# A change to a kernel

A Trainium2 kernel in raw Bass. Each change is traced through the code before it is run; then its result is given, and at the end why.

## The inputs

From the reference program:

~~~python
kernel_name = 'mk_decoder_postln_d1_seqx_r8_4e7def'
~~~

The reference program's inputs, by name, type and shape:

~~~text
x: float32 [128, 64, 128]
ctx_1024: float32 [128, 64, 128]
L0_attn_Wq: float32 [128, 128]
L0_attn_bq: float32 [128]
L0_attn_Wk: float32 [128, 128]
L0_attn_bk: float32 [128]
L0_attn_Wv: float32 [128, 128]
L0_attn_bv: float32 [128]
L0_attn_Wg: float32 [128, 128]
L0_attn_bg: float32 [128]
L0_attn_Wo: float32 [128, 128]
L0_attn_bo: float32 [128]
L0_attn_gamma: float32 [128]
L0_attn_beta: float32 [128]
L0_xattn_wq_w: float32 [128, 128]
L0_xattn_wq_b: float32 [128]
L0_xattn_wk_w: float32 [128, 128]
L0_xattn_wk_b: float32 [128]
L0_xattn_wv_w: float32 [128, 128]
L0_xattn_wv_b: float32 [128]
L0_xattn_wo_w: float32 [128, 128]
L0_xattn_wo_b: float32 [128]
L0_ffn_w_qkv: float32 [128, 384]
L0_ffn_w_o: float32 [128, 128]
L0_ffn_g1: float32 [128]
L0_ffn_b1: float32 [128]
L0_ffn_wg: float32 [128, 8]
L0_ffn_w1: float32 [8, 128, 512]
L0_ffn_bb1: float32 [8, 512]
L0_ffn_w2: float32 [8, 512, 128]
L0_ffn_bb2: float32 [8, 128]
L0_ffn_g2: float32 [128]
L0_ffn_b2: float32 [128]
~~~

## The kernel

This version passes the check below. Parts that the changes do not touch are left out, as marked.

~~~python
from contextlib import ExitStack
import numpy as np
import concourse.bass as bass
from concourse import mybir
F32 = mybir.dt.float32
F16 = mybir.dt.float16
BF16 = mybir.dt.bfloat16
U32 = mybir.dt.uint32
ALU = mybir.AluOpType
ACT = mybir.ActivationFunctionType
AX_X = mybir.AxisListType.X
P = 128
S = 64
H = 16
DH = 8
GT = 4
GW = GT * P
EPS = 1e-5
SCALE = DH ** -0.5
E_N = 8
F_N = 512
FC = F_N // P
KINDS = ("ret", "cross", "self")
RW = P + 2
REGION = 66
SPARE = E_N - 1
TRASH = 2 * (E_N + SPARE) * P
COLS = ["a_bq", "a_bk", "a_bg", "a_gamma", "a_beta", "x_bq", "x_bk", "x_bv", "ones_row", "k_zero",
        *(f"slot{i}" for i in range(8))]
ROWS = ["a_bv", "a_bo", "x_bo", "g1", "b1", "g2", "b2"]
HEAD_ROWS = np.array([(8 * (p // 64) + p % 8) * DH + p // 8 % 8 for p in range(P)])
def shape_constants():
    ident = np.eye(P, dtype=np.float32)
# ... lines 34 to 42 left out
def routing_constants(tiles):
    f = np.float32
    p = np.arange(P)[:, None]
    ids = TRASH + 2 * (np.arange(tiles)[None] * P + p)
# ... lines 47 to 49 left out
    return {"const_ids": ids.astype(f), "const_tri": np.triu(np.ones((P, P), f), 1),
            "const_rev": (E_N - np.arange(E_N, dtype=f))[None], "const_steps": np.arange(tiles, dtype=f)[None] * P,
            "const_blocks": np.arange(2 * tiles + E_N, dtype=f)[None],
            "const_region": np.tile(np.arange(E_N, dtype=f) * REGION * P, 2 * GT)[None], "const_pads": pads,
            "const_rows": np.arange(1, 2 * tiles + E_N, dtype=f)[None] * P}
# ... lines 55 to 57 left out
    def of(self, i):
        return self.sems[i % len(self.sems)]
    def __call__(self, i):
        return self.sems[i % len(self.sems)], max(i // len(self.sems) + 1, 0) * self.inc
def build(nc, x, ctxt, wmats, cols, rows, const_ident, const_masks, const_ids, const_tri, const_rev, const_steps, const_blocks, const_region, const_pads, const_rows, wg, w1, bb1t, w2, bb2, out):
    T_N = x.shape[0] * x.shape[1]
    NT = T_N // P
    NG = NT // GT
    pe, dve, act, pool, sp = nc.tensor, nc.vector, nc.scalar, nc.gpsimd, nc.sync
    ctx = ExitStack()
    in_ctx = [ctx]
    def sb(name, shape, dt=F32):
        return in_ctx[-1].enter_context(nc.sbuf_tensor(name, shape, dt))
    def sems(name, n):
        return [ctx.enter_context(nc.semaphore(f"{name}{r}")) for r in range(n)]
    def count(name, inc=1, turns=1):
        return Count(sems(name, turns), inc)
    xf = x.rearrange("b s d -> (b s) d")
    ctxf = ctxt.rearrange("b s d -> (b s) d")
    outf = out.rearrange("b s d -> (b s) d")
    ident = sb("ident", [P, P])
    ident16 = sb("ident16", [P, P], F16)
    row = sb("row", [P, len(ROWS), P])
    wg_sb = sb("wg_sb", [P, E_N])
    MT = 4
    NS = NT // MT
    U = 2 * NT
    NBLK = U + E_N - 1
    WW = 2 * F_N + FC + P
    W1, W2, B1, B2 = 0, F_N, 2 * F_N, 2 * F_N + FC
    buf = nc.dram_tensor("block_rows", ((E_N * REGION + 1 + SPARE) * P, RW), F32).ap()
    ydst = nc.dram_tensor("expert_rows", (TRASH + 2 * T_N, P), F32).ap()
    wx = sb("wx", [P, E_N, WW])
    ids = sb("ids", [P, NT])
    tri = sb("tri", [P, P])
    rev = sb("rev", [P, E_N])
    steps128 = sb("steps128", [P, NT])
    blocks_row = sb("blocks_row", [P, NBLK + 1])
    rows_at = sb("rows_at", [1, NBLK])
# ... lines 97 to 103 left out
    xs = sb("xs", [P, NT, RW])
# ... lines 105 to 111 left out
    masks_f = sb("masks_f", [P, 3 * S])
    masks_b = sb("masks_b", [P, 2, S], BF16)
    decay, mask_t, mask_s = masks_f[:, 0:S], masks_b[:, 0, :], masks_b[:, 1, :]
    W = sb("W", [P, wmats.shape[0], P])
    col = sb("col", [P, len(COLS)])
    region = sb("region", [1, 2 * GT * E_N])
# ... lines 118 to 141 left out
    st, mv, ve, rstd, nmr = ([[sb(f"{n_}{j}{p}", [P, GT, w_]) for p in range(2)] for j in range(2)]
                             for n_, w_ in (("st", 6), ("mv", 2), ("ve", 1), ("rstd", 1), ("nmr", 1)))
    in_ctx[0] = ctx
    bank = ctx.enter_context(nc.psum_tensor("bank", [P, 8, 512], F32))
# ... lines 146 to 153 stand in the diff
    l_K = count("l_K", 6 * 16, 2)
    l_M = count("l_M", 2 * 16, 2)
    l_x2 = count("l_x2", 16, 4)
    l_rows = count("l_rows", 2 * GT * 16, 2)
    f_xT, f_cT, f_G, f_Q, f_K, f_V, f_mT, f_OT, f_out = (count(f"f_{n}") for n in
                                                         ("xT", "cT", "G", "Q", "K", "V", "mT", "OT", "out"))
# ... lines 160 to 168 stand in the diff
    f_rd, f_O = count("f_rd"), count("f_O")
    def barrier():
        for e in (pe, dve, act, sp):
# ... lines 172 to 186 stand in the diff
        flat = b.ap() if len(b.shape) == 2 else b[tuple([slice(None)] * len(b.shape))].rearrange(f"p {letters} -> p ({letters})")
        engine = (pool, dve)[settings % 2]
        engine.memset(flat, 1.0 if b in Vh else 0.0).then_inc(s_set, 1)
        settings += 1
    pool.memset(minus_half[:, :], -0.5).then_inc(s_set, 1)
    pool.memset(onesb[:, :], 1.0).then_inc(s_set, 1)
# ... lines 193 to 199 stand in the diff
        flat = Kst[p][:, :, :].rearrange("p j t -> p (j t)")
        dve.tensor_scalar(flat, flat, ones_k, None, ALU.add).then_inc(s_set, 1)
    dve.tensor_copy(ident16[:, :], ident[:, :]).then_inc(s_set, 1)
# ... lines 203 to 226 stand in the diff
    END = TILES + 30
    def kind(g):
        return KINDS[g // NG]
    def column(name):
        return col[:, COLS.index(name):COLS.index(name) + 1]
    def brow(name):
        return row[:, ROWS.index(name), :].unsqueeze(1).broadcast_to([P, GT, P])
    def weights_of(g):
        w0 = {"ret": 0, "cross": 5, "self": 9}[kind(g)]
        return {n: W[:, w0 + j, :] for j, n in enumerate("QKVOG") if n != "G" or kind(g) == "ret"}
    def tiles_of(g):
        return xs[:, g % NG * GT:(g % NG + 1) * GT, 0:P]
    def group_rows(ap, g):
        return ap.rearrange("(q t p) d -> q p t d", t=GT, p=P)[g % NG]
    def upper(n):
        return P32[n % 2][:, :].bitcast(BF16)[:, 1::2]
    def softmaxed(g):
        return g - NG
    def routed(g):
        return g - 2 * NG
    def last(g):
# ... lines 248 to 255 stand in the diff
    def sp_stack(g):
        sp.wait_ge(*f_T(GT * (g - 2) + GT - 1))
        sp.wait_ge(*f_ql(g))
        for i in range(2):
            for term, q in enumerate((qh, qh, ql)):
                sp.dma_start(Qz[g % 2][2 * term + i:P:8, i, :, :], q[g % 2][i:P:2, :]).then_inc(l_Q.of(g), 16)
        sp.wait_ge(*f_kl(g))
        for i in range(2):
            for term, k in enumerate((kh, kl, kh)):
                sp.dma_start(Kst[g % 2][2 * term + i:P:8, :, :], k[g % 2][i:P:2, :]).then_inc(l_K.of(g), 16)
    def sp_maxima(g):
        m = softmaxed(g)
        sp.wait_ge(*f_T(GT * (g - 2) + GT - 1))
        sp.wait_ge(*f_mTs(m))
        for i in range(2):
            sp.dma_start(Qz[g % 2][6 + i:P:64, i, :, :], mT[m % 2][8 * i:8 * i + 8, :]).then_inc(l_M.of(m), 16)
    def sp_store(g):
        if kind(g) == "cross":
            sp.wait_ge(*f_y(g))
            sp.dma_start(group_rows(x2, g), tiles_of(g)).then_inc(l_x2.of(g - NG), 16)
    def sp_slot(s):
        g, k = s // GT, s % GT
        if k == 0:
            if begun(g + 1) and kind(g + 1) == "cross":
# ... lines 280 to 289 stand in the diff
            pe.wait_ge(*f_qh(g))
            pe.wait_ge(*f_Kz(softmaxed(g)))
        pe.wait_ge(*f_max(m - 1))
        causal = kind(g) == "self"
        if causal:
            for r in range(2):
                pe.matmul(bank[:, S_BANK + r, :], identb[:, :], mask_s.unsqueeze(1).broadcast_to([P, 8, S]), start=True, stop=False)
        for b in range(2):
            at = t * P + b * S
            for r in range(2):
                i = pe.matmul(bank[64 * b:64 * b + 64, S_BANK + r, :], qh[g % 2][64 * r:64 * r + 64, at:at + S],
                              Kz[g % 2][64 * r:64 * r + 64, :, at:at + S], start=not causal, stop=True)
# ... lines 302 to 307 stand in the diff
            if kind(g) != "ret":
                pe.wait_ge(*l_M(softmaxed(g)))
        pe.wait_ge(*f_P(n - 1))
        causal = kind(g) == "self"
        if causal:
            for r in range(2):
                pe.matmul(bank[:, T_BANK + r, :], identb[:, :], mask_t.unsqueeze(1).broadcast_to([P, 8, S]), start=True, stop=False)
# ... lines 315 to 323 left out
    def pe_sums(n):
# ... lines 325 to 331 left out
        up, lo = upper(n), Plo[n % 2]
# ... lines 333 to 346 left out
    def pe_first(g, k):
        w = weights_of(g)
        source = cT if kind(g) == "cross" else xT
        if k == 0:
            pe.wait_ge(*f_ql(g - 1))
            if kind(g) == "ret":
                pe.wait_ge(*l_x(g))
            else:
                pe.wait_ge(*f_y(g - NG))
# ... lines 356 to 361 stand in the diff
                pe.wait_ge(*l_c(g - NG))
                pe_turn(bankA, cg[g % 2]).then_inc(f_cT.of(g - NG), 1)
        if k == 2:
            if kind(g) == "ret":
                pe.wait_ge(*f_gate(g))
            if kind(g) == "cross":
                pe.wait_ge(*f_cTs(g - NG))
            if kind(g) == "self" and last(g - 6):
# ... lines 370 to 374 left out
    def pe_turn_rows(i):
# ... lines 376 to 382 left out
        pe_turn(bankA, tiles_of(i)).then_inc(f_hT.of(i), 1)
# ... lines 384 to 464 left out
    def act_first(g, k):
# ... lines 466 to 471 left out
        if k == 1 and kd == "ret":
            act.wait_ge(*f_OTg(g - 5))
            act.wait_ge(*f_G(g))
            act.activation(gate[g % 5][:, :], bankA, ACT.Sigmoid, bias=column("a_bg")).then_inc(f_gate.of(g), 1)
        if k == 1 and kd == "cross":
            act.wait_ge(*f_cT(g - NG))
            act.copy(cT[g % 2][:, :], bankA).then_inc(f_cTs.of(g - NG), 1)
        if k == 2:
            act.wait_ge(*l_K(g - 2))
            act.wait_ge(*f_K(g))
            act.activation(kh[g % 2][:, :], bankA, ACT.Identity,
                           bias=column({"ret": "a_bk", "cross": "x_bk", "self": "k_zero"}[kd])).then_inc(f_kh.of(g), 1)
        if k == 3:
# ... lines 485 to 488 left out
            act.activation(qh[g % 2][:, :], bankA, ACT.Identity,
                           bias=column({"ret": "a_bq", "cross": "x_bq", "self": "k_zero"}[kd])).then_inc(f_qh.of(g), 1)
    def act_key_blocks(g, slots):
        m = softmaxed(g)
        if m >= 2:
            act.wait_ge(*f_S(GT * (m - 2) + GT - 1))
        act.wait_ge(*f_kh(g))
        for slot in slots:
# ... lines 497 to 502 stand in the diff
            v = V32[:, :]
        else:
            act.wait_ge(*f_V(g))
            v = bankB
# ... lines 507 to 513 left out
    def act_turned(g):
        act.wait_ge(*f_out(g - 2))
        act.wait_ge(*f_OT(g))
        if kind(g) == "ret":
            act.activation(OT[g % 2][:, :], bankB, ACT.Identity, bias=column("a_beta"), scale=column("a_gamma")).then_inc(f_OTs.of(g), 1)
        else:
            act.activation(OT[g % 2][:, :], bankB, ACT.Identity,
                           bias=column("x_bv" if kind(g) == "cross" else "k_zero")).then_inc(f_OTs.of(g), 1)
# ... lines 522 to 525 left out
    def act_weights(n):
        act.wait_ge(*f_T(n))
        act.wait_ge(*f_PV(n - 2))
        act.activation(P32[n % 2][:, :], bank[:, T_BANK:T_BANK + 2, :].rearrange("p r n -> p (r n)"), ACT.Exp,
                       scale=SCALE).then_inc(f_P.of(n), 1)
    def act_normalise(j, g, v):
        act.wait_ge(*f_nm[j](g))
        for t in range(GT):
            i = act.activation(v[:, t, :], v[:, t, :], ACT.Identity, bias=nmr[j][g % 2][:, t, :], scale=rstd[j][g % 2][:, t, :])
        return i
    def act_slot(s):
# ... lines 537 to 543 left out
        if k == 1 and last(g - 6):
            act_turned_rows(routed(g - 6))
        if begun(g):
            act_first(g, k)
        if NG * GT <= s - LT < TILES:
            act_weights(s - LT)
        if k == 2 and begun(g) and kind(g) != "ret":
            act_key_blocks(g, range(0, 4))
        if k == 3 and begun(g) and kind(g) != "ret":
# ... lines 553 to 559 stand in the diff
        pool.wait_ge(*f_PV(n - 2))
# ... lines 561 to 566 stand in the diff
        pool.tensor_tensor(nmr[j][p][:, :, 0], mv[j][p][:, :, 0], rstd[j][p][:, :, 0], ALU.mult).then_inc(f_nm[j].of(g), 1)
    def pool_dispatch(i, t):
        pool.wait_ge(s_fill, 2 * 16)
        pool.wait_ge(*f_slots(i))
        for c in range(2):
            u = 2 * t + c
            pool.indirect_dma_start(buf[:, :], bass.IndirectOffsetOnAxis(slots[i % 2][:, u:u + 1], 0), xs[:, i * GT + t, :],
                                    None).then_inc(l_rows.of(i), 16)
    def pool_slot(s):
        g, k = s // GT, s % GT
        if k == 1 and begun(g) and kind(g) != "self":
            pool.wait_ge(*f_xT(g))
            pool.tensor_tensor(tiles_of(g), tiles_of(g), brow("a_bo" if kind(g) == "ret" else "x_bo"), ALU.add).then_inc(f_xb.of(g), 1)
# ... lines 580 to 591 stand in the diff
    def dve_maxima(n):
        m = n - NG * GT
        dve.wait_ge(*f_mT(m // GT - 2))
        dve.wait_ge(*f_S(m))
        columns = mx[m // GT % 2][:, n % GT, 0:H].rearrange("p (i r j) -> p r j i", i=2, r=2)
        dve.tensor_reduce(columns, bank[:, S_BANK:S_BANK + 2, :].rearrange("p r (j i k) -> p r j i k", i=2, k=S),
                          AX_X, ALU.max, negate=True).then_inc(f_max.of(m), 1)
    def dve_low(g, ready, slots_free, low, high, bias, done):
        dve.wait_ge(*slots_free)
        dve.wait_ge(*ready(g))
        dve.scalar_tensor_tensor(out=low[g % 2][:, :], in0=bankA, scalar=column(bias), in1=high[g % 2][:, :],
                                 op0=ALU.add, op1=ALU.subtract).then_inc(done.of(g), 1)
    def dve_values(g):
        vh = Vh[g % 3][:, :, :, 0:2 * DH].rearrange("p t c e -> p (t c) e")
        v = bankB
        if kind(g) == "ret":
            dve.wait_ge(*f_V(g))
            dve.tensor_tensor(V32[:, :].rearrange("p (t d) -> p t d", d=P), bankB.rearrange("p (t d) -> p t d", d=P), brow("a_bv"),
                              ALU.add).then_inc(f_V32.of(g), 1)
# ... lines 611 to 620 left out
    def dve_results(n):
# ... lines 622 to 632 left out
        for b in range(2):
            for i2 in range(2):
                half = slice(64 * i2, 64 * i2 + 64)
# ... lines 636 to 642 left out
    def dve_scalars(j, g, v):
        p = g % 2
        dve.wait_ge(*f_nm[j](g - 2))
        for t in range(GT):
            i = dve.bn_stats(st[j][p][:, t, :], v[:, t, :])
        i.then_inc(f_st[j].of(g), 1)
        dve.wait_ge(*f_st[j](g))
# ... lines 650 to 658 stand in the diff
            dve.wait_ge(*l_x2(g - 2 * NG))
        else:
            dve.wait_ge(*f_xb(g))
        dve.tensor_tensor(tiles_of(g), bankB.rearrange("p (t d) -> p t d", d=P), tiles_of(g), ALU.add).then_inc(f_r.of(g), 1)
    def dve_affine(g):
        i = routed(g)
        dve.wait_ge(*f_y(g))
        dve.tensor_tensor(tiles_of(g), tiles_of(g), brow("g1"), ALU.mult).then_inc(f_hg.of(i), 1)
        dve.wait_ge(*f_hg(i))
# ... lines 668 to 674 stand in the diff
    def dve_router(i):
        dve.wait_ge(*f_lg(i))
        if i >= 1:
            last_ = dve.tensor_tensor(places[:, :, :], bankA[:, GT * E_N:3 * GT * E_N].rearrange("p (u e) -> p u e", e=E_N),
                                      chosen[(i - 1) % 2][:, 0:2 * GT, :], ALU.mult)
            last_.then_inc(f_spread.of(i - 1), 1)
        if i < NG:
            last_ = dve.tensor_copy(lg[:, :, :], bankA[:, 0:GT * E_N].rearrange("p (t e) -> p t e", e=E_N))
            last_.then_inc(f_lgs.of(i), 1)
        if i >= 1:
            dve.wait_ge(*l_rows(i - 3))
            dve.wait_ge(*f_spread(i - 1))
            dve.tensor_reduce(place[:, :], places[:, :, :], AX_X, ALU.add).then_inc(f_place.of(i - 1), 1)
            dve.wait_ge(*f_place(i - 1))
            dve.tensor_scalar(slots[(i - 1) % 2][:, :], place[:, :], float(P), None, ALU.add).then_inc(f_slots.of(i - 1), 1)
    def dve_choose(i, c):
        n = 3 + i * (CHOICE) + 6 * c
        tiles = slice(i * GT, (i + 1) * GT)
        src = (lg, lg2)[c]
        best = (xs[:, tiles, P + 1], r2[:, :])[c]
        mine = chosen[i % 2][:, c:2 * GT:2, :]
        dve.tensor_reduce(m12[:, c, tiles], src[:, :, :], AX_X, ALU.max).then_inc(s_choice, 1)
        dve.wait_ge(s_choice, n + 1)
        dve.tensor_tensor(eq[:, :, :], src[:, :, :], m12[:, c, tiles].unsqueeze(2).broadcast_to([P, GT, E_N]),
                          ALU.is_equal).then_inc(s_choice, 1)
        dve.wait_ge(s_choice, n + 2)
        dve.tensor_tensor(pr[:, :, :], eq[:, :, :], rev_b, ALU.mult).then_inc(s_choice, 1)
        dve.wait_ge(s_choice, n + 3)
        dve.tensor_reduce(best, pr[:, :, :], AX_X, ALU.max).then_inc(s_choice, 1)
        dve.wait_ge(s_choice, n + 4)
        dve.tensor_tensor(mine, rev_b, best.unsqueeze(2).broadcast_to([P, GT, E_N]), ALU.is_equal).then_inc(s_choice, 1)
        dve.wait_ge(s_choice, n + 5)
        if c == 0:
            dve.scalar_tensor_tensor(out=lg2[:, :, :], in0=mine, scalar=-1e30, in1=lg[:, :, :],
                                     op0=ALU.mult, op1=ALU.add).then_inc(s_choice, 1)
            dve.wait_ge(s_choice, n + 6)
        else:
            with nc.allow_low_precision(reason="counts of at most 2 * NT, which bfloat16 holds exactly"):
                dve.tensor_reduce(chosen[(i + 1) % 2][:, 2 * GT, :], chosen[i % 2][:, :, :].rearrange("p u e -> p e u"), AX_X,
                                  ALU.add).then_inc(s_choice, 1)
    def dve_slot(s):
# ... lines 716 to 720 left out
        if NG * GT <= s - LS < TILES:
            dve_maxima(s - LS)
        if k == 3 and begun(g):
            dve_low(g, f_qh, l_Q(g - 2), ql, qh, {"ret": "a_bq", "cross": "x_bq", "self": "k_zero"}[kind(g)], f_ql)
        if k == 2 and begun(g):
            dve_low(g, f_kh, l_K(g - 2), kl, kh, {"ret": "a_bk", "cross": "x_bk", "self": "k_zero"}[kind(g)], f_kl)
        if 0 <= s - LT < NG * GT:
# ... lines 728 to 737 stand in the diff
            dve_routing_constants()
        if k == 1 and last(g - 5) and s - LT - 1 < TILES:
            dve_affine(g - 5)
        if k == 1 and (last(g - 6) or last(g - 7)):
            dve_router(routed(g - 6))
        if k == 1 and last(g - 5) and s - LT - 1 >= TILES:
            dve_affine(g - 5)
        if k == 2 and last(g - 6):
# ... lines 746 to 748 left out
    s_table = ctx.enter_context(nc.semaphore("s_table"))
    s_table_pe = ctx.enter_context(nc.semaphore("s_table_pe"))
    def pe_tables():
        pe.wait_ge(s_choice, 3 + CHOICE * NG)
        pe.matmul(bank[0:E_N, 0, 0:1], chosen[NG % 2][:, 2 * GT, :], onesb[:, 0:1], start=True, stop=True).then_inc(s_table_pe, 1)
        pe.wait_ge(s_table, 3)
        pe.matmul(bank[0:E_N, 1, 0:1], tri[0:E_N, 0:E_N], n_blocks[:, :], start=True, stop=True).then_inc(s_table_pe, 1)
# ... lines 756 to 759 left out
        pe.matmul(bank[0:1, 3, 0:NBLK], less[:, :], past[:, 1:], start=False, stop=True).then_inc(s_table_pe, 1)
    def dve_tables():
        dve.wait_ge(s_table_pe, 1)
        dve.tensor_copy(cnt[:, :], bank[0:E_N, 0, 0:1]).then_inc(s_table, 1)
        dve.wait_ge(s_table, 1)
        dve.tensor_scalar(fuller[:, :], steps128[0:E_N, :], cnt[:, :], None, ALU.is_lt).then_inc(s_table, 1)
        dve.wait_ge(s_table, 2)
        dve.tensor_reduce(n_blocks[:, :], fuller[:, :], AX_X, ALU.add).then_inc(s_table, 1)
        dve.wait_ge(s_table, 3)
        dve.scalar_tensor_tensor(out=less[:, :], in0=n_blocks[:, :], scalar=-float(P), in1=cnt[:, :], op0=ALU.mult,
                                 op1=ALU.add).then_inc(s_table, 1)
        dve.tensor_scalar(step[:, :], cnt[:, :], -1.0, float(REGION * P), ALU.mult, ALU.add).then_inc(s_table, 1)
        dve.wait_ge(s_table_pe, 2)
        dve.tensor_tensor(end_block[:, :], bank[0:E_N, 1, 0:1], n_blocks[:, :], ALU.add).then_inc(s_table, 1)
        dve.wait_ge(s_table, 6)
        dve.tensor_scalar(past[:, :], blocks_row[0:E_N, :], end_block[:, :], None, ALU.is_ge).then_inc(s_table, 1)
        dve.wait_ge(s_table_pe, 3)
        dve.tensor_copy(row_of[:, :], bank[0:1, 3, 0:NBLK]).then_inc(s_table, 1)
# ... lines 778 to 789 stand in the diff
            act_slot(s)
            pool_slot(s)
            dve_slot(s)
        for i in range(NG - 4, NG):
            sp.wait_ge(*l_x2(i))
        pe_tables()
        dve_tables()
# ... lines 797 to 804 stand in the diff
        wa = sb("wa", [P, NT])
        wb = sb("wb", [P, NT])
        xrow = [sb(f"xrow{p}", [P, RW]) for p in range(4)]
        ix2 = [sb(f"ix2_{p}", [P, 1], U32) for p in range(4)]
        hTb = [sb(f"hTb{p}", [P, P]) for p in range(2)]
# ... lines 810 to 828 stand in the diff
        def act_shares():
            act.wait_ge(s_dve, 1)
            act.activation(e12[:, :], d12[:, :], ACT.Exp).then_inc(s_act, 1)
        def dve_shares():
            dve.tensor_tensor(d12[:, :], m12[:, 1, :], m12[:, 0, :], ALU.subtract).then_inc(s_dve, 1)
            dve.wait_ge(s_act, 1)
            dve.tensor_scalar(s12[:, :], e12[:, :], 1.0, None, ALU.add).then_inc(s_dve, 1)
            dve.wait_ge(s_dve, 2)
            dve.reciprocal(wa[:, :], s12[:, :]).then_inc(s_dve, 1)
            dve.wait_ge(s_dve, 3)
            dve.tensor_tensor(wb[:, :], wa[:, :], e12[:, :], ALU.mult).then_inc(s_dve, 1)
# ... lines 840 to 846 stand in the diff
            sp.wait_ge(*l_rows(i))
        order = [*range(0, NBLK, 2), *range(1, NBLK, 2)]
        b_ld = count("b_ld", 16, 4)
        b_xT, b_xTs, b_we, b_z, b_g, b_y, b_ix, b_yo = (count(n_) for n_ in
                                                        ("b_xT", "b_xTs", "b_we", "b_z", "b_g", "b_y", "b_ix", "b_yo"))
        b_sc = count("b_sc", 16, 2)
        def sp_expert(s):
            sp.wait_ge(*b_xT(s - 4))
            sp.wait_ge(*b_ix(s - 4))
            first = sp.value_load(row_of[0:1, order[s]:order[s] + 1], min_val=0, max_val=(E_N * REGION + SPARE) * P)
            sp.dma_start(xrow[s % 4][:, :], buf[bass.ds(first, P), :]).then_inc(b_ld.of(s), 16)
        def pe_expert_turn(s):
            pe.wait_ge(*b_ld(s))
            pe.wait_ge(*b_xTs(s - 2))
            pe.transpose(bank[:, s % 2, 0:P], xrow[s % 4][:, 0:P], ident[:, :]).then_inc(b_xT.of(s), 1)
# ... lines 862 to 878 left out
        def act_expert_turned(s):
            act.wait_ge(*b_z(s - 2))
            act.wait_ge(*b_xT(s))
            act.copy(hTb[s % 2][:, :], bank[:, s % 2, 0:P]).then_inc(b_xTs.of(s), 1)
        def act_expert(s):
# ... lines 884 to 886 left out
            for c in range(FC):
                i = act.activation(G[b][:, c, :], bank[:, 2 + p, c * P:(c + 1) * P], ACT.Gelu_apprx_tanh,
                                   bias=we[b][:, B1 + c:B1 + c + 1])
            i.then_inc(b_g.of(s), 1)
        def dve_expert_weights(s):
            e = dve.value_load(expert_of[0:1, order[s]:order[s] + 1], min_val=0, max_val=E_N - 1)
            dve.wait_ge(*b_yo(s - 4))
            dve.wait_ge(*b_y(s - 4))
            dve.wait_ge(*b_g(s - 4))
            dve.tensor_copy(we[s % 4][:, :], wx[:, bass.ds(e, 1), :].rearrange("p o w -> p (o w)")).then_inc(b_we.of(s), 1)
        def dve_expert_out(s):
# ... lines 898 to 900 left out
            dve.tensor_tensor(yo[p][:, :], bank[:, 4 + p, 0:P], we[b][:, B2:B2 + P], ALU.add).then_inc(b_yo.of(s), 1)
        def pool_expert_rows(s):
            pool.wait_ge(*b_ld(s))
            pool.wait_ge(*b_sc(s - 4))
            pool.tensor_scalar(ix2[s % 4][:, :], xrow[s % 4][:, P + 1:P + 2], code[:, order[s]:order[s] + 1], xrow[s % 4][:, P:P + 1],
                               ALU.is_equal, ALU.add).then_inc(b_ix.of(s), 1)
        def pool_expert_out(s):
            pool.wait_ge(*b_ix(s))
# ... lines 909 to 915 stand in the diff
                pool_expert_out(s - 3)
            if s < NBLK:
                sp_expert(s)
# ... lines 919 to 921 left out
                pool_expert_rows(s)
            if 1 <= s <= NBLK:
                pe_expert_in(s - 1)
# ... lines 925 to 1023 stand in the diff
    moe_phase(x2, outf)
    return ctx
def lay_out(inputs):
    a = {k: np.asarray(v) for k, v in inputs.items()}
    A, X, N = (lambda n: a["L0_attn_" + n]), (lambda n: a["L0_xattn_" + n]), (lambda n: a["L0_ffn_" + n])
    ident, masks, ones_row = shape_constants()
    qkv = N("w_qkv")
    wmats = np.stack([A("Wq")[:, HEAD_ROWS], A("Wk")[:, HEAD_ROWS], A("Wv"), A("Wo"), A("Wg"),
                      X("wq_w").T[:, HEAD_ROWS], X("wk_w").T[:, HEAD_ROWS], X("wv_w").T, X("wo_w").T,
                      qkv[:, 0:P][:, HEAD_ROWS], qkv[:, P:2 * P][:, HEAD_ROWS], qkv[:, 2 * P:], N("w_o")])
    cols = np.stack([A("bq")[HEAD_ROWS], A("bk")[HEAD_ROWS], A("bg"), A("gamma"), A("beta"), X("wq_b")[HEAD_ROWS], X("wk_b")[HEAD_ROWS], X("wv_b"),
                     ones_row, np.zeros(P, np.float32), *(np.arange(P) % 8 == i for i in range(8))], 1).astype(np.float32)
    rows = np.stack([A("bv"), A("bo"), X("wo_b"), N("g1"), N("b1"), N("g2"), N("b2")])
# ... lines 1037 to 1051 left out
~~~

## The check

Each version is built for the chip and then run in the instruction-level simulator with its race detector on. The run must end, and the outputs must be finite and agree with the reference within bounds. A version can fail by a data race, a semaphore race, a deadlock, NaN or inf, wrong values, a read of memory that it has not written, or a refusal by the build. The simulator fills memory that was never written with NaN and refuses most reads of bytes that still belong to an earlier tile. The race detector takes semaphore waits and drains, with what follows from them, as order. Queue order serves between TensorE's matmuls and transposes, except in the row-tile case below; on another engine it does not order a compute instruction's write after an earlier compute instruction's read, whatever the distance. It also counts as data races, when nothing orders them, two engines on one PSUM bank and 32-partition quadrant, reads included; two matmuls from different row tiles of one tiling mode into one bank and quadrant; and two Pool instructions in which different Q7 cores both read or both write the same 16 partitions, the cores being counted from each operand's start partition. A wait on an engine's compute instruction covers its earlier compute instructions. Most reads of SBUF or PSUM bytes last written under another tensor's name are refused, padding included.

## Change 1, to the kernel above

~~~diff
--- before.py
+++ after.py
@@ -146,8 +146,8 @@
     S_BANK, T_BANK, PV_BANK = 0, 2, 4
     bankA, bankB = bank[:, 6, :], bank[:, 7, :]
     x2 = nc.dram_tensor("x2_scratch", (T_N, P), F32).ap()
-    s_w, s_fill, s_ld, s_set, s_bar, s_choice = (ctx.enter_context(nc.semaphore(n)) for n in (
-        "s_w", "s_fill", "s_ld", "s_set", "s_bar", "s_choice"))
+    s_w, s_fill, s_set, s_bar, s_choice = (ctx.enter_context(nc.semaphore(n)) for n in (
+        "s_w", "s_fill", "s_set", "s_bar", "s_choice"))
     l_x = count("l_x", 16, NG)
     l_c = count("l_c", 16, 2)
     l_Q = count("l_Q", 6 * 16, 2)
@@ -160,9 +160,9 @@
     f_xTs, f_cTs, f_gate, f_qh, f_kh, f_Vh, f_mTs, f_OTs, f_On, f_y, f_Kz = (count(f"f_{n}") for n in (
         "xTs", "cTs", "gate", "qh", "kh", "Vh", "mTs", "OTs", "On", "y", "Kz"))
     f_ql, f_kl, f_V32, f_Vl, f_r = (count(f"f_{n}") for n in ("ql", "kl", "V32", "Vl", "r"))
-    f_st, f_mv, f_ve = ([count(f"f_{n}{j}") for j in range(2)] for n in ("st", "mv", "ve"))
+    f_st, f_mv = ([count(f"f_{n}{j}") for j in range(2)] for n in ("st", "mv"))
     f_xb, f_OTg = (count(f"f_{n}") for n in ("xb", "OTg"))
-    f_rs, f_nm = ([count(f"f_{n}{j}") for j in range(2)] for n in ("rs", "nm"))
+    f_ve, f_rs, f_nm = ([count(f"f_{n}{j}") for j in range(2)] for n in ("ve", "rs", "nm"))
     f_hT, f_hTs, f_lg, f_hg, f_h, f_lgs, f_spread, f_place, f_slots = (count(f"f_{n}") for n in (
         "hT", "hTs", "lg", "hg", "h", "lgs", "spread", "place", "slots"))
     f_S, f_max, f_T, f_P, f_Pl, f_PV = (count(f"f_{n}") for n in ("S", "max", "T", "P", "Pl", "PV"))
@@ -172,15 +172,23 @@
             e.drain().then_inc(s_bar, 1)
         for e in (pe, dve, act, pool, sp):
             e.wait_ge(s_bar, 4)
-    loads = 0
-    for dst, src in ((ident[:, :], const_ident), (masks_f[:, :], const_masks),
-                     (W[:, :, :], wmats.rearrange("w p n -> p w n")), (col[:, :], cols),
-                     (wg_sb[:, :], wg)):
-        sp.dma_start(dst, src).then_inc(s_ld, 16)
-        loads += 16
-    for n in range(len(ROWS)):
-        sp.dma_start(row[:, n, :], rows[n:n + 1, :].broadcast_to([P, P])).then_inc(s_ld, 16)
-        loads += 16
+    l_ident, l_first, l_col, l_row, l_masks, l_others = (ctx.enter_context(nc.semaphore(n)) for n in (
+        "l_ident", "l_first", "l_col", "l_row", "l_masks", "l_others"))
+    xg = xf.rearrange("(q t p) d -> q p t d", t=GT, p=P)
+    FIRST = 3
+    def sp_rows(q):
+        sp.dma_start(xs[:, q * GT:(q + 1) * GT, 0:P], xg[q]).then_inc(l_x.of(q), 16)
+    by_row = wmats.rearrange("w p n -> p w n")
+    sp.dma_start(ident[:, :], const_ident).then_inc(l_ident, 16)
+    sp_rows(0)
+    sp.dma_start(W[:, 0:5, :], by_row[:, 0:5, :]).then_inc(l_first, 16)
+    sp.dma_start(col[:, :], cols).then_inc(l_col, 16)
+    sp.dma_start(masks_f[:, :], const_masks).then_inc(l_masks, 16)
+    sp.dma_start(row[:, :, :], rows.unsqueeze(0).broadcast_to([P, len(ROWS), P])).then_inc(l_row, 16)
+    for q in range(1, FIRST):
+        sp_rows(q)
+    sp.dma_start(W[:, 5:, :], by_row[:, 5:, :]).then_inc(l_others, 16)
+    sp.dma_start(wg_sb[:, :], wg).then_inc(l_others, 16)
     settings = 0
     for b in [*Qz, *Kst, *mx, *Vh]:
         letters = " ".join("abc"[:len(b.shape) - 1])
@@ -193,7 +201,9 @@
     pool.memset(ones8[:, :], 1.0).then_inc(s_set, 1)
     pool.memset(chosen[0][:, 2 * GT, :], 0.0).then_inc(s_set, 1)
     settings += 4
-    dve.wait_ge(s_ld, loads)
+    dve.wait_ge(l_ident, 16)
+    dve.wait_ge(l_col, 16)
+    dve.wait_ge(l_masks, 16)
     dve.wait_ge(s_set, settings)
     ones_k = col[:, COLS.index("ones_row"):COLS.index("ones_row") + 1]
     for p in range(2):
@@ -203,24 +213,30 @@
     dve.tensor_copy(identb[:, :], ident[:, :]).then_inc(s_set, 1)
     dve.tensor_copy(masks_b[:, :, :].rearrange("p m s -> p (m s)"), masks_f[:, S:]).then_inc(s_set, 1)
     settings += 5
-    for e in (pe, act, pool, dve, sp):
-        e.wait_ge(s_ld, loads)
-        e.wait_ge(s_set, settings)
-    mixture_loads = 16 * (10 + E_N)
+    dve.wait_ge(s_set, settings)
+    dve.wait_ge(l_row, 16)
+    pool.wait_ge(s_set, settings)
+    pool.wait_ge(l_row, 16)
+    act.wait_ge(l_col, 16)
+    pe.wait_ge(l_ident, 16)
     CHOICE = 12
-    def load_mixture():
-        for dst_, src_ in ((wx[:, :, W1:W1 + F_N], w1.rearrange("e d f -> d e f")),
-                           (wx[:, :, B1:B1 + FC], bb1t.rearrange("p (e c) -> p e c", c=FC)),
-                           (wx[:, :, B2:B2 + P], bb2.rearrange("e d -> (e d)").unsqueeze(0).broadcast_to([P, E_N * P])
-                            .rearrange("p (e d) -> p e d", d=P)),
-                           (ids[:, :], const_ids), (tri[:, :], const_tri), (rows_at[:, :], const_rows), (region[:, :], const_region),
-                           (rev[:, :], const_rev.broadcast_to([P, E_N])),
-                           (steps128[:, :], const_steps.broadcast_to([P, NT])),
-                           (blocks_row[:, :], const_blocks.broadcast_to([P, NBLK + 1]))):
-            sp.dma_start(dst_, src_).then_inc(s_w, 16)
-        for e_ in range(E_N):
-            sp.dma_start(wx[:, e_, W2:W2 + F_N].rearrange("f (c d) -> f c d", d=P),
-                         w2[e_].rearrange("(c f) d -> f c d", f=P)).then_inc(s_w, 16)
+    mixture = [(wx[:, :, B1:B1 + FC], bb1t.rearrange("p (e c) -> p e c", c=FC)),
+               (wx[:, :, B2:B2 + P], bb2.rearrange("e d -> (e d)").unsqueeze(0).broadcast_to([P, E_N * P])
+                .rearrange("p (e d) -> p e d", d=P)),
+               (ids[:, :], const_ids), (tri[:, :], const_tri), (rows_at[:, :], const_rows), (region[:, :], const_region),
+               (rev[:, :], const_rev.broadcast_to([P, E_N])),
+               (steps128[:, :], const_steps.broadcast_to([P, NT])),
+               (blocks_row[:, :], const_blocks.broadcast_to([P, NBLK + 1])),
+               (wx[:, :, W1:W1 + F_N], w1.rearrange("e d f -> d e f")),
+               *((wx[:, e_, W2:W2 + F_N].rearrange("f (c d) -> f c d", d=P), w2[e_].rearrange("(c f) d -> f c d", f=P))
+                 for e_ in range(E_N))]
+    def sp_mixture(j):
+        if j < len(mixture):
+            sp.dma_start(*mixture[j]).then_inc(s_w, 16)
+        else:
+            sp.dma_start(buf[(E_N * REGION + 1) * P:, :], const_pads[E_N * P:, :]).then_inc(s_fill, 16)
+            sp.dma_start(buf[0:E_N * REGION * P, :].rearrange("(e r) w -> e r w", e=E_N)[:, 0:P, :],
+                         const_pads[0:E_N * P, :].rearrange("(e p) w -> e p w", p=P)).then_inc(s_fill, 16)
     LS, LT = 5, 10
     GROUPS = 3 * NG
     TILES = GROUPS * GT
@@ -248,8 +264,6 @@
         return 2 * NG <= g < GROUPS
     def begun(g):
         return 0 <= g < GROUPS
-    def sp_load(g):
-        sp.dma_start(tiles_of(g), group_rows(xf, g)).then_inc(l_x.of(g), 16)
     def sp_load_context(g):
         sp.wait_ge(*f_cT(g - NG - 2))
         sp.dma_start(cg[g % 2][:, :, :], group_rows(ctxf, g)).then_inc(l_c.of(g - NG), 16)
@@ -280,10 +294,16 @@
                 sp_load_context(g + 1)
         if k == 1 and begun(g - 2) and kind(g - 2) != "ret":
             sp_maxima(g - 2)
-        if k == 1 and begun(g - 5):
-            sp_store(g - 5)
+        if k == 1 and begun(g - 6):
+            sp_store(g - 6)
         if k == 2 and begun(g - 1):
+            if g == 1:
+                sp.wait_ge(s_set, settings)
             sp_stack(g - 1)
+        if k == 3 and FIRST <= g + FIRST < NG:
+            sp_rows(g + FIRST)
+        if NG <= s <= NG + len(mixture):
+            sp_mixture(s - NG)
     def pe_scores(n):
         g, t, m = n // GT, n % GT, n - NG * GT
         if t == 0:
@@ -302,6 +322,8 @@
         i.then_inc(f_S.of(m), 1)
     def pe_weights(n):
         g, t = n // GT, n % GT
+        if n == 0:
+            pe.wait_ge(s_set, settings)
         if t == 0:
             pe.wait_ge(*l_Q(g))
             pe.wait_ge(*l_K(g))
@@ -356,6 +378,8 @@
             pe_turn(bankA, tiles_of(g)).then_inc(f_xT.of(g), 1)
         if k == 1:
             pe.wait_ge(*f_xTs(g))
+            if g in (0, NG):
+                pe.wait_ge(*((l_others, 32) if g else (l_first, 16)))
             if kind(g) == "ret":
                 pe.matmul(bankA, w["G"], xT[g % 2][:, :], start=True, stop=True).then_inc(f_G.of(g), 1)
             if kind(g) == "cross":
@@ -497,6 +521,8 @@
             i = act.activation(Kz[g % 2][:, slot, :], kh[g % 2][:, :], ACT.Identity, scale=column(f"slot{slot}"))
         return i
     def act_values(g):
+        if g == 0:
+            act.wait_ge(s_set, settings)
         act.wait_ge(*f_PV(GT * (g - 3) + GT - 1))
         if kind(g) == "ret":
             act.wait_ge(*f_V32(g))
@@ -553,7 +579,9 @@
             act_key_blocks(g, range(4, 8)).then_inc(f_Kz.of(softmaxed(g)), 1)
         if k == 0 and begun(g - 4) and kind(g - 4) == "ret":
             act_normalise(0, g - 4, O[g % 2]).then_inc(f_On.of(g - 4), 1)
-        if k == 0 and begun(g - 5):
+        if k == 0 and begun(g - 6) and not last(g - 6):
+            act_normalise(1, g - 6, tiles_of(g - 6)).then_inc(f_y.of(g - 6), 1)
+        if k == 0 and last(g - 5):
             act_normalise(1, g - 5, tiles_of(g - 5)).then_inc(f_y.of(g - 5), 1)
     def pool_low(n):
         pool.wait_ge(*f_P(n))
@@ -561,6 +589,10 @@
         pool.tensor_tensor(Plo[n % 2][:, :], P32[n % 2][:, :], upper(n), ALU.subtract).then_inc(f_Pl.of(n), 1)
     def pool_rescale(j, g):
         p = g % 2
+        pool.wait_ge(*(f_On, f_y)[j](g - 2))
+        pool.wait_ge(*f_mv[j](g))
+        pool.tensor_scalar(ve[j][p][:, :, 0], mv[j][p][:, :, 1], EPS, None, ALU.add).then_inc(f_ve[j].of(g), 1)
+        pool.tensor_scalar(mv[j][p][:, :, 0], mv[j][p][:, :, 0], -1.0, None, ALU.mult)
         pool.wait_ge(*f_ve[j](g))
         pool.tensor_tensor(rstd[j][p][:, :, 0], ve[j][p][:, :, 0], minus_half[:, :], ALU.pow).then_inc(f_rs[j].of(g), 1)
         pool.wait_ge(*f_rs[j](g))
@@ -580,12 +612,14 @@
         if k == 2 and begun(g - 4) and kind(g - 4) == "ret":
             pool.wait_ge(*f_OTs(g - 4))
             pool.tensor_tensor(OT[g % 2][:, :], OT[g % 2][:, :], gate[(g - 4) % 5][:, :], ALU.mult).then_inc(f_OTg.of(g - 4), 1)
-        if k == 0 and begun(g - 4) and kind(g - 4) == "ret":
-            pool_rescale(0, g - 4)
-        if k == 0 and begun(g - 5):
+        if k == 0 and last(g - 5):
             pool_rescale(1, g - 5)
         if 0 <= s - LT < TILES:
             pool_low(s - LT)
+        if k == 3 and begun(g - 3) and kind(g - 3) == "ret":
+            pool_rescale(0, g - 3)
+        if k == 1 and begun(g - 5) and not last(g - 5):
+            pool_rescale(1, g - 5)
         i = routed((s - 2) // GT - 7)
         if 0 <= i < NG:
             pool_dispatch(i, (s - 2) % GT)
@@ -650,9 +684,6 @@
         for t in range(GT):
             i = dve.bn_aggr(mv[j][p][:, t, :], st[j][p][:, t, :])
         i.then_inc(f_mv[j].of(g), 1)
-        dve.wait_ge(*f_mv[j](g))
-        dve.tensor_scalar(ve[j][p][:, :, 0], mv[j][p][:, :, 1], EPS, None, ALU.add)
-        dve.tensor_scalar(mv[j][p][:, :, 0], mv[j][p][:, :, 0], -1.0, None, ALU.mult).then_inc(f_ve[j].of(g), 1)
     def dve_residual(g):
         dve.wait_ge(*f_out(g))
         if kind(g) == "self":
@@ -668,7 +699,7 @@
         dve.tensor_tensor(tiles_of(g), tiles_of(g), brow("b1"), ALU.add).then_inc(f_h.of(i), 1)
     rev_b = rev[:, :].unsqueeze(1).broadcast_to([P, GT, E_N])
     def dve_routing_constants():
-        dve.wait_ge(s_w, mixture_loads)
+        dve.wait_ge(s_w, 16 * len(mixture))
         dve.tensor_copy(trib[:, :], tri[:, :]).then_inc(s_choice, 1)
         dve.tensor_copy(regionb[:, :], region[:, :]).then_inc(s_choice, 1)
         dve.tensor_copy(xs[:, :, P], ids[:, :]).then_inc(s_choice, 1)
@@ -728,10 +759,13 @@
             dve_decayed(s - LT)
         if 0 <= s - LT - 1 < TILES and (s - LT - 1) % 2:
             dve_results(s - LT - 1)
-        if k == 3 and begun(g - 3) and kind(g - 3) == "ret":
+        if k == 2 and begun(g - 3) and kind(g - 3) == "ret":
             dve.wait_ge(*f_O(2 * (g - 3) + 1))
             dve_scalars(0, g - 3, O[(g - 3) % 2])
-        if k == 3 and begun(g - 4):
+        if k == 1 and begun(g - 5) and not last(g - 5):
+            dve.wait_ge(*f_r(g - 5))
+            dve_scalars(1, g - 5, tiles_of(g - 5))
+        if k == 3 and last(g - 4):
             dve.wait_ge(*f_r(g - 4))
             dve_scalars(1, g - 4, tiles_of(g - 4))
         if s == 2 * NG * GT:
@@ -778,12 +812,6 @@
         dve.tensor_scalar(expert_of[:, :], bank[:, 2, 0:NBLK], float(E_N - 1), None, ALU.min).then_inc(s_table, 1)
         dve.tensor_scalar(code[:, :], bank[:, 2, 0:NBLK], -1.0, float(E_N), ALU.mult, ALU.add).then_inc(s_table, 1)
     def attention():
-        for g in range(NG):
-            sp_load(g)
-        load_mixture()
-        sp.dma_start(buf[(E_N * REGION + 1) * P:, :], const_pads[E_N * P:, :]).then_inc(s_fill, 16)
-        sp.dma_start(buf[0:E_N * REGION * P, :].rearrange("(e r) w -> e r w", e=E_N)[:, 0:P, :],
-                     const_pads[0:E_N * P, :].rearrange("(e p) w -> e p w", p=P)).then_inc(s_fill, 16)
         for s in range(END):
             sp_slot(s)
             pe_slot(s)
@@ -797,8 +825,8 @@
         barrier()
     def moe_phase(x_src, dst):
         attention_ctx.close()
-        x_t = [sb(f"x_t{p}", [P, MT, P]) for p in range(2)]
-        y_t = [sb(f"y_t{p}", [P, MT, 2, P]) for p in range(2)]
+        x2b = sb("x2b", [P, NT, P])
+        y_t = [sb(f"y_t{p}", [P, MT, 2, P]) for p in range(3)]
         d12 = sb("d12", [P, NT])
         e12 = sb("e12", [P, NT])
         s12 = sb("s12", [P, NT])
@@ -810,19 +838,12 @@
         we = [sb(f"we{p}", [P, WW]) for p in range(4)]
         G = [sb(f"G{p}", [P, FC, P]) for p in range(4)]
         yo = [sb(f"yo{p}", [P, P]) for p in range(2)]
-        acc = [sb(f"acc{p}", [P, MT, P]) for p in range(2)]
-        t2a = [sb(f"t2a_{p}", [P, MT, P]) for p in range(2)]
-        t1 = [sb(f"t1_{p}", [P, MT, P]) for p in range(2)]
-        t2 = [sb(f"t2_{p}", [P, MT, P]) for p in range(2)]
-        t3 = [sb(f"t3_{p}", [P, MT, P]) for p in range(2)]
-        res = [sb(f"res{p}", [P, MT, P]) for p in range(2)]
-        mst = [sb(f"mst{p}", [P, MT, 6]) for p in range(4)]
-        mmv = [sb(f"mmv{p}", [P, MT, 2]) for p in range(4)]
-        mve = [sb(f"mve{p}", [P, MT]) for p in range(4)]
-        mrs = [sb(f"mrs{p}", [P, MT]) for p in range(4)]
-        nmean = [sb(f"nmean{p}", [P, MT]) for p in range(4)]
-        nmr_m = [sb(f"nmr_m{p}", [P, MT]) for p in range(4)]
-        mh4 = sb("mh4", [P, MT])
+        t1 = [sb(f"t1_{p}", [P, MT, P]) for p in range(3)]
+        t2, t3, res = ([sb(f"{n}_{p}", [P, MT, P]) for p in range(2)] for n in ("t2", "t3", "res"))
+        mst = [sb(f"mst{p}", [P, 2 * MT, 6]) for p in range(2)]
+        mmv = [sb(f"mmv{p}", [P, 2 * MT, 2]) for p in range(2)]
+        mve, mrs, nmr_m = ([sb(f"{n}{p}", [P, 2 * MT]) for p in range(2)] for n in ("mve", "mrs", "nmr_m"))
+        mh8 = sb("mh8", [P, 2 * MT])
         x_by_step = x_src.rearrange("(q t p) d -> q p t d", t=MT, p=P)
         o_by_step = dst.rearrange("(q t p) d -> q p t d", t=MT, p=P)
         s_dve, s_act = (ctx.enter_context(nc.semaphore(n)) for n in ("s_dve", "s_act"))
@@ -840,7 +861,7 @@
             dve.wait_ge(s_dve, 4)
         dve_shares()
         act_shares()
-        pool.memset(mh4[:, :], -0.5).then_inc(s_set, 1)
+        pool.memset(mh8[:, :], -0.5).then_inc(s_set, 1)
         pool.wait_ge(s_table, 10)
         sp.wait_ge(s_table, 10)
         for i in range(NG - 2, NG):
@@ -909,7 +930,19 @@
             pool.wait_ge(*b_yo(s))
             pool.indirect_dma_start(ydst[:, :], bass.IndirectOffsetOnAxis(ix2[s % 4][:, :], 0), yo[s % 2][:, :],
                                     None).then_inc(b_sc.of(s), 16)
+        x_ld = count("x_ld", 16, NS)
+        x_b = count("x_b")
+        def sp_x(q):
+            sp.dma_start(x2b[:, q * MT:(q + 1) * MT, :], x_by_step[q]).then_inc(x_ld.of(q), 16)
+        def pool_x(q):
+            x_q = x2b[:, q * MT:(q + 1) * MT, :]
+            pool.wait_ge(*x_ld(q))
+            pool.tensor_tensor(x_q, x_q, brow("b2"), ALU.add).then_inc(x_b.of(q), 1)
         for s in range(NBLK + 3):
+            if s % 8 == 0 and s // 8 < NS:
+                sp_x(s // 8)
+            if s % 8 == 6 and s // 8 < NS:
+                pool_x(s // 8)
             if s >= 3:
                 pe_expert_out(s - 3)
                 dve_expert_out(s - 3)
@@ -925,99 +958,98 @@
                 act_expert(s - 1)
         for s in range(NBLK - 2, NBLK):
             sp.wait_ge(*b_sc(s))
+        g_ld = count("g_ld", 16, 3)
         g_sto = count("g_sto", 16, 2)
-        g_ld = count("g_ld", 16, 2)
-        g_x = count("g_x", 16, 2)
-        g_half, g_acc, g_t1, g_t2a, g_t2, g_t3, g_res = (count(f"g_{n_}") for n_ in ("half", "acc", "t1", "t2a", "t2", "t3", "res"))
-        g_st, g_mv, g_ve, g_rs, g_pw = ([count(f"g_{w_}{j}") for j in range(2)] for w_ in ("st", "mv", "ve", "rs", "pw"))
+        g_h, g_half, g_acc, g_st, g_mv, g_ve, g_pw, g_rs, g_t1, g_t2, g_t3, g_res = (count(f"g_{n_}") for n_ in (
+            "h", "half", "acc", "st", "mv", "ve", "pw", "rs", "t1", "t2", "t3", "res"))
         y_by_step = ydst[TRASH:, :].rearrange("(q t p c) d -> q p t c d", t=MT, p=P, c=2)
-        def br(name):
-            return row[:, ROWS.index(name), :].unsqueeze(1).broadcast_to([P, MT, P])
+        def acc(s):
+            return bank[:, s % 4, :].rearrange("p (t d) -> p t d", d=P)
+        def halves(q):
+            return (0 if q < NS else MT), (2 * MT if q >= 3 else MT)
         def sp_combine_rows(s):
-            sp.wait_ge(*g_acc(s - 2))
-            sp.dma_start(y_t[s % 2][:, :, :, :], y_by_step[s]).then_inc(g_ld.of(s), 16)
-        def sp_combine_inputs(s):
-            sp.wait_ge(*g_t3(s - 2))
-            sp.dma_start(x_t[s % 2][:, :, :], x_by_step[s]).then_inc(g_x.of(s), 16)
+            sp.wait_ge(*g_acc(s - 3))
+            sp.dma_start(y_t[s % 3][:, :, :, :], y_by_step[s]).then_inc(g_ld.of(s), 16)
+        def sp_combine_store(s):
+            sp.wait_ge(*g_res(s))
+            sp.dma_start(o_by_step[s], res[s % 2][:, :, :]).then_inc(g_sto.of(s), 16)
+        def pe_combine(s):
+            if s == 0:
+                pe.wait_ge(*b_yo(NBLK - 1))
+            pe.wait_ge(*g_t1(s - 4))
+            pe.matmul(acc(s), ident[:, :], xs[:, s * MT:(s + 1) * MT, 0:P], start=True, stop=True).then_inc(g_h.of(s), 1)
         def dve_mix(s):
-            p = s % 2
-            dve.wait_ge(*g_t1(s - 2))
+            dve.wait_ge(*g_h(s))
             dve.wait_ge(*g_ld(s))
+            for c, share, done in ((1, wa, g_half), (0, wb, g_acc)):
+                for t in range(MT):
+                    i = dve.scalar_tensor_tensor(out=acc(s)[:, t, :], in0=y_t[s % 3][:, t, c, :], scalar=share[:, s * MT + t:s * MT + t + 1],
+                                                 in1=acc(s)[:, t, :], op0=ALU.mult, op1=ALU.add)
+                i.then_inc(done.of(s), 1)
+                dve.wait_ge(*done(s))
+        def dve_moments(q):
+            lo, hi = halves(q)
+            dve.wait_ge(*g_rs(q - 2))
+            if q >= 3:
+                dve.wait_ge(*g_t3(q - 3))
+            for u in range(lo, hi):
+                v = acc(q) if u < MT else t3[(q - 3) % 2]
+                i = dve.bn_stats(mst[q % 2][:, u, :], v[:, u % MT, :])
+            i.then_inc(g_st.of(q), 1)
+            dve.wait_ge(*g_st(q))
+            for u in range(lo, hi):
+                i = dve.bn_aggr(mmv[q % 2][:, u, :], mst[q % 2][:, u, :])
+            i.then_inc(g_mv.of(q), 1)
+        def pool_rescale_last(q):
+            lo, hi = halves(q)
+            p = q % 2
+            pool.wait_ge(*g_t1(min(q - 2, NS - 1)))
+            pool.wait_ge(*g_res(q - 5))
+            pool.wait_ge(*g_mv(q))
+            pool.tensor_scalar(mve[p][:, lo:hi], mmv[p][:, lo:hi, 1], EPS, None, ALU.add).then_inc(g_ve.of(q), 1)
+            pool.tensor_scalar(mmv[p][:, lo:hi, 0], mmv[p][:, lo:hi, 0], -1.0, None, ALU.mult)
+            pool.wait_ge(*g_ve(q))
+            pool.tensor_tensor(mrs[p][:, lo:hi], mve[p][:, lo:hi], mh8[:, lo:hi], ALU.pow).then_inc(g_pw.of(q), 1)
+            pool.wait_ge(*g_pw(q))
+            pool.tensor_tensor(nmr_m[p][:, lo:hi], mmv[p][:, lo:hi, 0], mrs[p][:, lo:hi], ALU.mult).then_inc(g_rs.of(q), 1)
+        def pool_affine(s):
+            pool.wait_ge(*g_t1(s))
+            pool.tensor_tensor(t2[s % 2][:, :, :], t1[s % 3][:, :, :], brow("g2"), ALU.mult).then_inc(g_t2.of(s), 1)
+            pool.wait_ge(*x_b(s))
+            pool.wait_ge(*g_res(s - 2))
+            pool.wait_ge(*g_t2(s))
+            pool.tensor_tensor(t3[s % 2][:, :, :], t2[s % 2][:, :, :], x2b[:, s * MT:(s + 1) * MT, :], ALU.add).then_inc(g_t3.of(s), 1)
+        def act_normed(q, j, o, v):
             for t in range(MT):
-                i = dve.scalar_tensor_tensor(out=acc[p][:, t, :], in0=y_t[p][:, t, 1, :], scalar=wa[:, s * MT + t:s * MT + t + 1],
-                                             in1=xs[:, s * MT + t, 0:P], op0=ALU.mult, op1=ALU.add)
-            i.then_inc(g_half.of(s), 1)
-            dve.wait_ge(*g_half(s))
-            for t in range(MT):
-                i = dve.scalar_tensor_tensor(out=acc[p][:, t, :], in0=y_t[p][:, t, 0, :], scalar=wb[:, s * MT + t:s * MT + t + 1],
-                                             in1=acc[p][:, t, :], op0=ALU.mult, op1=ALU.add)
-            i.then_inc(g_acc.of(s), 1)
-        def dve_last_residual(s):
-            p = s % 2
-            dve.wait_ge(*g_x(s))
-            dve.wait_ge(*g_t2(s))
-            dve.wait_ge(*g_res(s - 2))
-            dve.tensor_tensor(t3[p][:, :, :], t2[p][:, :, :], x_t[p][:, :, :], ALU.add).then_inc(g_t3.of(s), 1)
-        def dve_moments(s, j, v, ready):
-            w = 2 * j + s % 2
-            dve.wait_ge(*ready(s))
-            for t in range(MT):
-                i = dve.bn_stats(mst[w][:, t, :], v[:, t, :])
-            i.then_inc(g_st[j].of(s), 1)
-            dve.wait_ge(*g_st[j](s))
-            for t in range(MT):
-                i = dve.bn_aggr(mmv[w][:, t, :], mst[w][:, t, :])
-            i.then_inc(g_mv[j].of(s), 1)
-            dve.wait_ge(*g_rs[j](s - 2))
-            dve.wait_ge(*g_mv[j](s))
-            dve.tensor_scalar(mve[w][:, :], mmv[w][:, :, 1], EPS, None, ALU.add)
-            dve.tensor_scalar(nmean[w][:, :], mmv[w][:, :, 0], -1.0, None, ALU.mult).then_inc(g_ve[j].of(s), 1)
-        def pool_rescale_last(s, j):
-            w = 2 * j + s % 2
-            pool.wait_ge(*(g_t1, g_res)[j](s - 2))
-            pool.wait_ge(*g_ve[j](s))
-            pool.tensor_tensor(mrs[w][:, :], mve[w][:, :], mh4[:, :], ALU.pow).then_inc(g_pw[j].of(s), 1)
-            pool.wait_ge(*g_pw[j](s))
-            pool.tensor_tensor(nmr_m[w][:, :], nmean[w][:, :], mrs[w][:, :], ALU.mult).then_inc(g_rs[j].of(s), 1)
-        def pool_affine(s):
-            p = s % 2
-            pool.wait_ge(*g_t1(s))
-            pool.tensor_tensor(t2a[p][:, :, :], t1[p][:, :, :], br("g2"), ALU.mult).then_inc(g_t2a.of(s), 1)
-            pool.wait_ge(*g_t3(s - 2))
-            pool.wait_ge(*g_t2a(s))
-            pool.tensor_tensor(t2[p][:, :, :], t2a[p][:, :, :], br("b2"), ALU.add).then_inc(g_t2.of(s), 1)
-        def act_normed(s, j, o, v):
-            w = 2 * j + s % 2
-            act.wait_ge(*g_rs[j](s))
-            for t in range(MT):
-                i = act.activation(o[:, t, :], v[:, t, :], ACT.Identity, bias=nmr_m[w][:, t:t + 1], scale=mrs[w][:, t:t + 1])
+                u = j * MT + t
+                i = act.activation(o[:, t, :], v[:, t, :], ACT.Identity, bias=nmr_m[q % 2][:, u:u + 1], scale=mrs[q % 2][:, u:u + 1])
             return i
-        def act_first_norm(s):
-            act.wait_ge(*g_t2a(s - 2))
-            act_normed(s, 0, t1[s % 2], acc[s % 2]).then_inc(g_t1.of(s), 1)
-        def act_last_norm(s):
-            act.wait_ge(*g_sto(s - 2))
-            act_normed(s, 1, res[s % 2], t3[s % 2]).then_inc(g_res.of(s), 1)
-            act.wait_ge(*g_res(s))
-            act.dma_start(o_by_step[s], res[s % 2][:, :, :]).then_inc(g_sto.of(s), 16)
-        for s in range(NS + 3):
-            if s < NS:
-                sp_combine_rows(s)
-                dve_mix(s)
-            if 1 <= s <= NS:
-                sp_combine_inputs(s - 1)
-                act_first_norm(s - 1)
-                pool_affine(s - 1)
-            if 2 <= s <= NS + 1:
-                dve_last_residual(s - 2)
-            if s < NS:
-                dve_moments(s, 0, acc[s % 2], g_acc)
-                pool_rescale_last(s, 0)
-            if 2 <= s <= NS + 1:
-                dve_moments(s - 2, 1, t3[s % 2], g_t3)
-                pool_rescale_last(s - 2, 1)
-            if s >= 3:
-                act_last_norm(s - 3)
+        def act_first_norm(q):
+            act.wait_ge(*g_t2(q - 3))
+            act.wait_ge(*g_rs(q))
+            act_normed(q, 0, t1[q % 3], acc(q)).then_inc(g_t1.of(q), 1)
+        def act_last_norm(q):
+            act.wait_ge(*g_sto(q - 5))
+            act.wait_ge(*g_rs(q))
+            act_normed(q, 1, res[(q - 3) % 2], t3[(q - 3) % 2]).then_inc(g_res.of(q - 3), 1)
+        for q in range(2):
+            sp_combine_rows(q)
+        for q in range(NS + 3):
+            if q + 2 < NS:
+                sp_combine_rows(q + 2)
+            if q < NS:
+                pe_combine(q)
+                dve_mix(q)
+            if 2 <= q < NS + 2:
+                pool_affine(q - 2)
+            if q < NS or q >= 3:
+                dve_moments(q)
+                pool_rescale_last(q)
+            if q < NS:
+                act_first_norm(q)
+            if q >= 3:
+                act_last_norm(q)
+                sp_combine_store(q - 3)
         for s in range(NS - 2, NS):
             sp.wait_ge(*g_sto(s))
     attention()
~~~

### Trace

1. The hunks in order.
 - Semaphores: `s_ld` goes; `f_ve` moves in the lists.
 - Loads: `s_ld` splits into `l_ident`, `l_first`, `l_col`, `l_row`, `l_masks`, `l_others`; `row` is one DMA; `xs` groups 0 to 2 are loaded at the start.
 - Setup waits become per engine; `mixture` is now a list.
 - SP slots: `sp_store` moves to g-6; `sp_rows` and `sp_mixture` are new.
 - Late waits: `pe_weights` n==0, `pe_first` k==1, `act_values` g==0.
 - Layer-norm scalars: `ve` and the negation move from DVE to Pool; the slots shift.
 - Mixture: `x2b`, three `y_t`, and `acc` in PSUM banks 0 to 3 through a PE identity matmul; joined moments of 2*MT columns; stores from SP.

2. Who waits for each load? PE: `l_ident` before everything; `l_first` at g=0, k=1, before the first use of `W[:, 0:5]`; `(l_others, 32)` at g=NG, k=1, the sum of both DMAs, covering `W[:, 5:]` and `wg_sb`. DVE waits for ident, col, masks and row; Pool for row; ACT for col. `xs` rows keep `l_x(g)` with one semaphore per group. Each printed reader is behind its own load.

3. Settings. `s_set` is counted by Pool and DVE, and waited for at full totals. PE reads `Qz`/`Kst` first in `pe_weights(0)`, SP writes them first in `sp_stack(0)` at g=1, and ACT's guarded place is `act_values(0)`. Each has the wait in front. `pe_turn`'s body is left out; its printed calls before slot 10 take fp32 tiles. Closed for what is printed.

4. Group loads. k==3 with `FIRST <= g + FIRST < NG` gives q=3..NG-1, which with 0..2 covers all. `REGION = 66` suggests NT=64, NG=NS=16, NBLK=135. Group g+3 is issued in group g after `sp_stack(g-1)`, whose `f_T(GT*(g-3)+3)` belongs to slot 4g+1. No cycle.

5. Mixture loads. The list has 9+1+8=18 entries, so slots 16 to 33 issue them and slot 34 issues both fills (32 on `s_fill`). DVE waits for 16*18 at slot 128; `pe_tables` reads `tri` after `s_table` 3, which follows that. `pool_dispatch` waits for `s_fill` 32. Closed.

6. `pool_rescale`. DVE ends at `f_mv`; Pool waits for it, writes `ve` (`f_ve`), then negates `mv[..,0]` with no increment. Is the negation ordered before `nmr`? The pow comes after it and increments `f_rs`; the wait on `f_rs(g)` covers earlier Pool compute instructions. DVE rewrites `mv` after `f_nm(g-2)`. ACT's reads of `nmr` and `rstd` are covered by the new `(f_On, f_y)[j](g - 2)`. All operands are SBUF, which GpSimd may use, and all start at partition 0.

7. The switch between schedules. Group 31 (cross): DVE at group 36 k=1, Pool 36 k=1, ACT 37 k=0. Group 32 (self): DVE 36 k=3, Pool 37 k=0, ACT 37 k=0 after group 31's line. The single-turn counters therefore rise in order. Pool for 33 at 38 k=0 needs `f_y(31)`, ACT 37 k=0. For j=0, group g's last result is slot 4g+14, that is group g+3 k=2, and `dve_results` stands before the moved `dve_scalars`. Pool follows at k=3 and ACT at g+4 k=0. No deadlock.

8. `sp_store` at g-6 waits for `f_y(g-6)`, produced at k=0 of that group. Self residuals, which overwrite these tiles, wait for `l_x2`; the final four `l_x2` waits stand before SP reads `x2` in `sp_x`.

9. `x2b`. `sp_x(q)` at s=8q up to 120, `pool_x` at 8q+6 up to 126, below NBLK+3=138. `x_ld` has NS semaphores, so each DMA has its own. Pool adds `brow("b2")` of [P,4,P], with MT=GT. `pool_affine` waits for `x_b(s)`. (t1·g2)+(x+b2) equals the old sum. Each slice is written under the name `x2b` before it is read.

10. Space under NT=64: about 96 KB for the mixture tensors beside roughly 80 KB of printed persistent ones, well under the 208 KiB usable. The exact total cannot be formed because allocation lines are left out.

11. PSUM `acc`. PE writes bank s%4 with start=True, 512 fp32, one bank. For s=0 it waits for `b_yo(NBLK-1)`, which follows the last expert's Gelu reads and so all earlier ACT reads of banks 0 to 3. Later it waits for `g_t1(s-4)`. DVE waits for `g_h(s)`; ACT reads after `g_rs(q)`, which follows DVE's `g_mv(q)`. So at each moment one engine owns the bank.
 DVE's `scalar_tensor_tensor` has one PSUM tensor input, `acc`, and SBUF `y_t`; the Trainium skill's PSUM page says a second PSUM tensor input would read as zeros, which is not the case here. The output is fp32. The c=1/`wa`, c=0/`wb` pairing is unchanged.

12. `y_t`: loads 0 and 1 before the loop, then q+2 up to 15. Slot s%3 is reused after `g_acc(s-3)`, which is after both halves and after `g_ld(s-3)` was waited for, so the three `g_ld` semaphores have no overlap. SP at q waits for `g_acc(q-1)` and `g_res(q-3)`, neither depending on a later SP load.

13. Joined moments. q=0..2: columns 0..3; 3..15: 0..7; 16..18: 4..7. DVE waits for `g_rs(q-2)` before rewriting `mst`/`mmv`, and `g_t3(q-3)` before reading `t3`. Pool waits for `g_t1(min(q-2, 15))` and `g_res(q-5)`, both readers of parity q-2's `nmr_m` and `mrs`; q=18 gives `g_t1(15)` and `g_res(13)`. `mh8`'s memset is covered by Pool's wait on its own later `g_ve`.

14. Is `t2[s%2]` rewritten over an unordered Pool read by `t3(s-2)`? At q=4: t2(2) is issued after rescale(3), whose `g_mv(3)` follows DVE's `g_t3(0)`; so the read is ordered. `t3[s%2]` waits for `g_res(s-2)`. `t1[q%3]` waits for `g_t2(q-3)`. `res` waits for `g_sto(q-5)`, the store two before, which also orders the two `g_sto` turns.

15. Do the new addresses after `attention_ctx.close()` meet live attention bytes? PE, DVE, ACT and SP are drained by `barrier()`; Pool's results are consumed through semaphores, and SP waits for the last `l_rows` before `sp_x`. Where `slots` is allocated is left out, so DVE's early `d12` write against the last dispatches cannot be checked fully. No printed line puts them together.

16. No fault follows from the printed lines. The riskiest new access is the shared PSUM `acc`, closed by `pe.wait_ge(*b_yo(NBLK - 1))`, `g_t1(s - 4)` and `g_rs(q)`; next is the `t2` reuse, closed by `g_t3`→`g_mv`. The forecast is a pass, with the remaining doubt on hidden allocation and setup readers.

Verdict before the run: it passes the check (chance of passing: 80 in 100).

### Result

The version passed the check.

## Why change 1 passed

A near version failed with a data race:

~~~text
RaceCondition: Single-core race (core 0)
WRITE(block_rows) without proper synchronization with prior op WRITE(block_rows) that updates s_fill to 16, but this WRITE only waited on s_fill >= 0. Both are SDMA packets (numbered per (queue, engine) ring, over the whole run, in the order their producers registered them): prior is packets on HWDGE queue of SP (qSPDynamicHW) engines 0,1,2,3,4,5,6,7 (#51 on engine 0); current is packets on HWDGE queue of SP (qSPDynamicHW) engines 0,1,2,3,4,5,6,7 (#53 on engine 0): same ring (engine 0), but no packet from #51 up to (not including) #53 carries DMB or WB, and a bit on the later packet itself ord [cut]
[cut]
~~~

From that version to this one:

~~~diff
--- before.py
+++ after.py
@@ -236,6 +236,6 @@
         else:
             sp.dma_start(buf[(E_N * REGION + 1) * P:, :], const_pads[E_N * P:, :]).then_inc(s_fill, 16)
-        sp.dma_start(buf[0:E_N * REGION * P, :].rearrange("(e r) w -> e r w", e=E_N)[:, 0:P, :],
-                     const_pads[0:E_N * P, :].rearrange("(e p) w -> e p w", p=P)).then_inc(s_fill, 16)
+            sp.dma_start(buf[0:E_N * REGION * P, :].rearrange("(e r) w -> e r w", e=E_N)[:, 0:P, :],
+                         const_pads[0:E_N * P, :].rearrange("(e p) w -> e p w", p=P)).then_inc(s_fill, 16)
     LS, LT = 5, 10
     GROUPS = 3 * NG
~~~

The fragile place is `sp_mixture`, which SP calls for slots `NG` to `NG + len(mixture)`: 19 calls. `mixture` has 18 entries, so only the last call, `j` = 18, takes the `else:` branch. Both fills of `block_rows` sit there. Each runs once, and together they bring `s_fill` to the 32 that `pool.wait_ge(s_fill, 2 * 16)` needs.

Nothing orders the two, and nothing has to. One writes from row `(E_N * REGION + 1) * P` on. The other writes the first `P` rows of each expert's `REGION * P`, all below `E_N * REGION * P`.

In the near version the second `sp.dma_start` stands outside the `else:`, so all 19 calls issue it, onto the same rows. The message reports two such writes, the later having waited only on `s_fill >= 0`. Both ran on engines 0 to 7; by the Trainium skill's page on DMA the engine count divides the slowest dimension, which fits the region fill's outer 8. They are likely the calls `j` = 0 and `j` = 1.

The deciding rule is in the message and the same page: sharing a ring does not order two DMAs' writes to the same bytes; a wait on the first one's semaphore does. The repeated bytes come from the same `const_pads`, so a value change is not shown.

On a chip. No chip run of this version is shown, and a pass in the simulator leaves that open.

The trace in hindsight. The forecast was right. Step 5 decided the part that the near version breaks: 9+1+8=18 entries in slots 16 to 33, and both fills once at slot 34, for 32 on `s_fill`. It did not ask whether the two unordered fills overlap; their row ranges are disjoint. The sizes with `NT`=64 in steps 4, 5, 7, 9, 10, 12 and 13 rested on a guess from `REGION = 66`; steps 3, 10 and 15 named left-out lines. The pass settles, for the simulator, step 15's doubt over `slots` and step 10's over space.

To carry over. When setup DMAs move into a function called once per slot, count the calls that reach each `dma_start`; a DMA issued again onto the same DRAM rows must be ordered after the earlier one's completion, for instance by a wait on its semaphore, because the queue does not order the writes.
